# Embedding lookup, three-layer compressed interaction network and dense top layers

A Trainium2 kernel in raw Bass, and a series of changes to it. Each change is traced through the code, then its result is given.

The kernel takes 2048 samples in 16 groups of four chunks; a chunk is 32 samples by 16 embedding dimensions, or 512 columns. GpSimd gathers embeddings, TensorE transposes them into `turned` (the two halves of `hi_copy`), ScalarE moves them to `stage`, and the sync engine stores them and, together with DMAs issued by ScalarE, reloads them as `x0_diag` and `x0_pairs`. VectorE multiplies pairs of features into the four-slot ring `prod`, and TensorE accumulates layers 0, 1 and 2 in `z`. Some tiles are split: for every split but the single-tile ones (which use `half_parts`), ScalarE writes a rounded high part into `hi_parts`, VectorE or GpSimd subtracts it to give the low part, and TensorE sums three products of the parts. Counting semaphores order the engines: `prod_ready`, `hi_ready`, `hi_copied`, `lo_ready` and `slot_free` for the ring, `turned_ready`, `stage_ready` and `xt_stored` for the transposed data.

## The inputs

The reference program's inputs, by name, type and shape:

~~~text
dense_ctx: float32 [2048, 16]
ids: int32 [2048, 39]
tbl_0: float32 [12500, 16]
tbl_1: float32 [1250, 16]
tbl_2: float32 [125000, 16]
tbl_3: float32 [1000, 16]
tbl_4: float32 [125000, 16]
tbl_5: float32 [12500, 16]
tbl_6: float32 [12500, 16]
tbl_7: float32 [1250, 16]
tbl_8: float32 [1250, 16]
tbl_9: float32 [1000, 16]
tbl_10: float32 [1000, 16]
tbl_11: float32 [1000, 16]
tbl_12: float32 [1000, 16]
tbl_13: float32 [1250, 16]
tbl_14: float32 [1250, 16]
tbl_15: float32 [1000, 16]
tbl_16: float32 [125000, 16]
tbl_17: float32 [12500, 16]
tbl_18: float32 [1250, 16]
tbl_19: float32 [1250, 16]
tbl_20: float32 [12500, 16]
tbl_21: float32 [125000, 16]
tbl_22: float32 [125000, 16]
tbl_23: float32 [1000, 16]
tbl_24: float32 [1250, 16]
tbl_25: float32 [1000, 16]
tbl_26: float32 [1000, 16]
tbl_27: float32 [1000, 16]
tbl_28: float32 [1000, 16]
tbl_29: float32 [12500, 16]
tbl_30: float32 [12500, 16]
tbl_31: float32 [1000, 16]
tbl_32: float32 [1000, 16]
tbl_33: float32 [12500, 16]
tbl_34: float32 [125000, 16]
tbl_35: float32 [125000, 16]
tbl_36: float32 [1250, 16]
tbl_37: float32 [1000, 16]
tbl_38: float32 [125000, 16]
W_top1: float32 [272, 512]
b_top1: float32 [512]
W_top2: float32 [512, 256]
b_top2: float32 [256]
W_top3: float32 [256, 1]
L0_rec_w0: float32 [39, 39, 128]
L0_rec_w1: float32 [39, 64, 128]
L0_rec_w2: float32 [39, 64, 128]
L0_rec_b0: float32 [128]
L0_rec_b1: float32 [128]
L0_rec_b2: float32 [128]
~~~

## The kernel

This version passes the check below.

~~~python
import concourse.bass as bass
from concourse import mybir
from contextlib import ExitStack
F32 = mybir.dt.float32
I32 = mybir.dt.int32
F32R = mybir.dt.float32r
ALU = mybir.AluOpType
ACT = mybir.ActivationFunctionType
AXIS = mybir.AxisListType
B, F, D, P = 2048, 39, 16, 128
S = 128
HALF = S // 2
GROUPS = B // P
CHUNKS = 4
CB = P // CHUNKS
N = CB * D
DIAG = 3
T0 = 7
R0 = DIAG * F
R0_LAST = 2 * F
TX = 20
WRAP = 20
COLS = B * D
QUAD = 4
RING = 4
SL0, SLX = -(-T0 // QUAD), TX // QUAD
SLC = SL0 + 2 * SLX
L0_FIRST = range(0, T0, QUAD)
FIRST_TILE = (0, 4, 16, 8, 12)
V, G = "VectorE", "GpSimd"
SPLITS = {0: [(0, 0, 2, V)],
          1: [(0, 0, 2, G), (1, 0, 2, G), (2, 0, 2, V), (2, 3, 1, V), (3, 0, 2, V), (4, 0, 2, V)],
          2: [(0, 0, 2, G), (1, 0, 2, G), (2, 0, 2, G), (2, 3, 1, G), (3, 0, 2, G), (3, 2, 2, V),
              (4, 0, 2, G)]}
EARLY = {1: 5, 2: 4}
SPLITS_C = sum(len(SPLITS[n]) for n in SPLITS)
def lows(n, engine):
    return sum(who == engine for _, _, _, who in SPLITS[n])
LOWS_C = {who: sum(lows(n, who) for n in SPLITS) for who in (V, G)}
COPIES_C = lows(1, V) + lows(2, V)
assert lows(0, G) == 0
GATHERS_AHEAD = 20
GATHERS_AT = [range(20, 30), range(30, F), range(0, 10), range(10, 20)]
PARTS = 6
PLACES, tile = {}, 0
for n in (1, 0, 2):
    PLACES[n] = []
    for _, _, m, _ in SPLITS[n]:
        PLACES[n].append(tile % PARTS)
        tile += m if m > 1 else 0
assert all(place + m <= PARTS for n in SPLITS for (_, _, m, _), place in zip(SPLITS[n], PLACES[n]))
SPLIT_TILES = {n: [(FIRST_TILE if n else L0_FIRST)[k] + at + i
                   for k, at, m, _ in SPLITS[n] for i in range(m) if m > 1] for n in SPLITS}
PLAIN_TILES = {n: [t for t in range(TX - 1 if n else T0) if t not in SPLIT_TILES[n]] for n in SPLITS}
W_ORDER = (1, 2, 0)
W_SPLITS = {n: len(SPLIT_TILES[n]) + (n > 0) for n in SPLITS}
X0_DIAG_DMAS, X0_PAIRS_DMAS, ST_DMAS = 2 * DIAG, 3, 4
RAW_DMAS, WEIGHT_DMAS, TOP_DMAS = 2, 3, 10
H1, H2, DENSE = 512, 256, 16
DENSE_ROWS = 2 * 32 + DENSE
BT2, WT3 = 3 + H1 // P, 3 + (H1 + H2) // P
COLUMNS = WT3 + H2 // P
NB = 512
assert CB < NB < B and all(k == 0 for k, _, _, _ in SPLITS[0])
def top_order():
    steps = []
    for n in range(B // NB + 1):
        if n < B // NB:
            steps += [("h1", n, m) for m in range(H1 // P)]
        if n > 0:
            steps += [("h2", n - 1, m) for m in range(H2 // P)] + [("y", n - 1, 0)]
    return steps
TOP_ORDER = top_order()
TOP_STEPS = len(TOP_ORDER)
def last_h1(n):
    return TOP_ORDER.index(("h1", n, H1 // P - 1)) + 1
def build(nc, tables, ids, dense_t, w0f, w0s, w1, w2, small, wt1, wt1c, wt2, out):
    xt = nc.dram_tensor("x0_transposed", [F + WRAP, COLS], F32, kind="Internal").ap()
    sums = nc.dram_tensor("sums", [2, P, B], F32, kind="Internal").ap()
    ctx = ExitStack()
    with ctx:
        def sb(name, shape, dt=F32):
            return ctx.enter_context(nc.sbuf_tensor(name, shape, dt))
        def ps(name):
            return ctx.enter_context(nc.psum_tensor(name, [P, N], F32))
        def sem(name):
            return ctx.enter_context(nc.semaphore(name))
        x0_pairs = [sb(f"x0_pairs{i}", [P, TX, N]) for i in range(2)]
        x0_diag = sb("x0_diag", [P, T0 + 1, N])
        prod = sb("prod", [P, RING, QUAD, N])
        hi_parts = sb("hi_parts", [P, PARTS, N], F32R)
        lo_parts = sb("lo_parts", [P, PARTS, N], F32R)
        half_parts = sb("half_parts", [P, N], F32R)
        logit01 = sb("logit01", [P, NB])
        logit2 = sb("logit2", [P, NB])
        idx = sb("idx", [P, F], I32)
        emb = sb("emb", [P, F * D])
        stage = sb("stage", [P, CHUNKS, D // 2, CB])
        ident = sb("ident", [P, P])
        w_plain = [sb(f"w{n}_plain", [P, len(PLAIN_TILES[n]), S]) for n in SPLITS]
        w_hi = [sb(f"w{n}_hi", [P, W_SPLITS[n], S], F32R) for n in SPLITS]
        w_lo = [sb(f"w{n}_lo", [P, W_SPLITS[n], S], F32R) for n in SPLITS]
        columns = sb("columns", [P, COLUMNS])
        b0_sb, b1_sb, b2_sb = (columns[:, i:i + 1] for i in range(3))
        bt1_sb, bt2_sb, wt3_sb = (columns[:, i:j] for i, j in ((3, BT2), (BT2, WT3), (WT3, COLUMNS)))
        def early_part(first, tiles):
            return x0_pairs[1][:, first:first + 4, :].rearrange("p a n -> p (a n)")[:, 0:tiles * S]
        w0_raw, w0_swapped = early_part(0, T0)[0:R0], early_part(4, T0)[0:R0]
        w_raw = [w0_raw[:, 0:W_SPLITS[0] * S], early_part(8, W_SPLITS[1]), early_part(12, W_SPLITS[2])]
        def top_part(first, n):
            return x0_pairs[0][:, first:first + n, :].rearrange("p a n -> p (a n)")
        wt1a_sb, wt1b_sb, wt1c_sb = top_part(0, 1), top_part(1, 1), top_part(2, 1)[0:DENSE_ROWS]
        wt2_sb = top_part(3, 2).rearrange("p (t n) -> p t n", n=H2)
        dense_sb = top_part(5, 4)[0:DENSE_ROWS]
        h2_sb = top_part(9, 4).rearrange("p (i m n) -> p i m n", i=2, n=NB)
        y_sb = top_part(5, 4)[96:97]
        early01, early2 = top_part(17, 3), top_part(13, 3)
        window01, window2 = logit01[:, NB - P:], logit2[:, NB - P:]
        h1_sb = x0_diag[:].rearrange("p (i m) n -> p i m n", i=2)
        dense_parts = hi_parts[0:DENSE_ROWS, 0:B // N].rearrange("p t n -> p (t n)")
        wt1c_parts = half_parts[0:DENSE_ROWS]
        z = [ps("z0"), ps("z1"), ps("z2")]
        hi_copy = ctx.enter_context(nc.psum_tensor("hi_copy", [P, 2, N], F32))
        turned = [hi_copy[:, 0, :], hi_copy[:, 1, :]]
        direct01 = ps("direct01")
        xk1, xk2 = ps("xk1"), ps("xk2")
        xk0 = xk2
        top = [z[0], z[1], direct01, xk1, xk2, z[2]]
        swapped_in = sem("swapped_in")
        raw_in = sem("raw_in")
        w0_summed = sem("w0_summed")
        w_hi_ready = sem("w_hi_ready")
        w_split = sem("w_split")
        weights_in = sem("weights_in")
        top_weights_in = sem("top_weights_in")
        ident_zero = sem("ident_zero")
        ident_ready = sem("ident_ready")
        first_idx_in = sem("first_idx_in")
        idx_in = sem("idx_in")
        waits_held = sem("waits_held")
        gathered = sem("gathered")
        turned_ready = sem("turned_ready")
        stage_ready = sem("stage_ready")
        xt_stored = sem("xt_stored")
        x0_diag_in = sem("x0_diag_in")
        x0_pairs_in = [sem(f"x0_pairs_in{i}") for i in range(2)]
        prod_ready = sem("prod_ready")
        hi_ready = sem("hi_ready")
        hi_copied = sem("hi_copied")
        xk0_ready = sem("xk0_ready")
        lo_ready = {V: sem("lo_vector_ready"), G: sem("lo_gpsimd_ready")}
        slot_free = sem("slot_free")
        xk_ready = [sem("xk1_ready"), sem("xk2_ready")]
        direct01_ready = sem("direct01_ready")
        direct2_ready = sem("direct2_ready")
        summed01 = sem("summed01")
        summed2 = sem("summed2")
        windows_zero = sem("windows_zero")
        window01_stored = sem("window01_stored")
        window2_stored = sem("window2_stored")
        h_ready = sem("h_ready")
        h_relu = sem("h_relu")
        top_hi_ready = sem("top_hi_ready")
        top_lo_ready = sem("top_lo_ready")
        y_stored = sem("y_stored")
        def low_part(engine, layer, pos, at, m, place, copy, done):
            held, rows = prod[:, pos % RING], P if layer else R0
            if m == 1:
                hi = direct01[0:HALF] if copy else half_parts[0:HALF].bitcast(F32)
                engine.tensor_tensor(half_parts[0:HALF], held[0:HALF, at, :], hi,
                                     ALU.subtract).then_inc(done, 1)
            else:
                hi = (hi_copy[0:rows, 0:m, :] if copy else
                      hi_parts[0:rows, place:place + m, :].bitcast(F32))
                engine.tensor_tensor(lo_parts[0:rows, place:place + m, :], held[0:rows, at:at + m, :],
                                     hi, ALU.subtract).then_inc(done, 1)
        def diag_band(engine, chunk, i):
            rows = slice(i * F, (i + 1) * F)
            shifted = bass.AP(tensor=chunk.tensor, offset=chunk[i:i + F].offset,
                              ap=[[COLS, F], [DIAG * COLS, T0], [1, N]])
            engine.dma_start(x0_diag[rows, 0:T0, :], shifted).then_inc(x0_diag_in, 16)
            engine.dma_start(x0_diag[rows, T0, :], chunk[0:F]).then_inc(x0_diag_in, 16)
        def pairs_half(engine, chunk, c, half):
            src = chunk[half:half + F - 1].rearrange("(t two) n -> t two n", two=2)[:, 0, :]
            engine.dma_start(x0_pairs[c % 2][half * HALF:(half + 1) * HALF, 0:TX - 1, :],
                             src.partition_broadcast(HALF)).then_inc(x0_pairs_in[c % 2], 16)
        block = ctx.enter_context(nc.Block())
        @block.sync
        def _(sp):
            sp.dma_start(idx[:], ids[0:P, :]).then_inc(first_idx_in, 16)
            sp.dma_start(w0_swapped, w0s).then_inc(swapped_in, 16)
            sp.dma_start(w0_raw, w0f).then_inc(swapped_in, 16)
            plain = [len(PLAIN_TILES[n]) for n in (1, 2)]
            for raw, w, first in zip(w_raw[1:], (w1, w2), plain):
                sp.dma_start(raw.rearrange("p (t s) -> p t s", s=S), w[:, first:]).then_inc(raw_in, 16)
            loads = [(w_plain[1][:], w1[:, 0:plain[0]]), (w_plain[2][:], w2[:, 0:plain[1]]),
                     (columns[:], small)]
            assert len(loads) == WEIGHT_DMAS
            for dst, src in loads:
                sp.dma_start(dst, src).then_inc(weights_in, 16)
            sums_done = sp.alloc_register("sums_done")
            slots_done = sp.alloc_register("slots_done")
            def ahead(value):
                return value if isinstance(value, int) else sp.snap(value)
            def store_group(bt):
                first = ahead(bt * (P * D))
                sp.wait_ge(stage_ready, 2 * (bt + 1))
                cols = xt[:, bass.ds(first, P * D)].rearrange(
                    "f (c e n) -> f c e n", c=CHUNKS, e=2)
                for half in range(2):
                    src = stage[half:2 * F:2].rearrange("p c d b -> p c (d b)")
                    sp.dma_start(cols[0:F, :, half, :], src).then_inc(xt_stored, 16)
                    sp.dma_start(cols[F:F + WRAP, :, half, :], src[0:WRAP]).then_inc(xt_stored, 16)
            def load_chunk(bt, c):
                first = ahead(bt * (P * D) + c * N)
                sums = bt * CHUNKS + c
                slots = sums * SLC - SLC + SL0 + 1
                if not isinstance(bt, int):
                    sp.reg_mov(sums_done, sums)
                    sp.reg_mov(slots_done, slots)
                    sums, slots = sums_done, slots_done
                if c == 0:
                    sp.wait_ge(xt_stored, 16 * ST_DMAS * (bt + 1))
                if not (isinstance(bt, int) and bt == c == 0):
                    sp.wait_ge(summed2, sums)
                chunk = xt[:, bass.ds(first, N)]
                for i in range(DIAG - 1):
                    diag_band(sp, chunk, i)
                if isinstance(bt, int) and bt == c == 0:
                    sp.wait_ge(x0_diag_in, 16 * X0_DIAG_DMAS)
                else:
                    sp.wait_ge(prod_ready, slots)
                pairs_half(sp, chunk, c, 0)
                src = chunk[F - 1:F].rearrange("o n -> (o n)")
                sp.dma_start(x0_pairs[c % 2][:, TX - 1, :], src.partition_broadcast(P)
                             ).then_inc(x0_pairs_in[c % 2], 16)
            def store_window(which, bt):
                window, stored = ((window01, window01_stored), (window2, window2_stored))[which]
                cols = sums[which, :, bass.ds(ahead(bt * P), P)]
                sp.dma_start(cols, window).then_inc(stored, 16)
            def load_top():
                sp.wait_ge(prod_ready, (GROUPS * CHUNKS - 1) * SLC + SL0 + 1)
                sp.wait_ge(window01_stored, 16 * GROUPS)
                sp.wait_ge(window2_stored, 16 * GROUPS)
                loads = [
                    (wt1a_sb[0:HALF], wt1[HALF:P]), (wt1a_sb[HALF:P], wt1[0:HALF]),
                    (wt1b_sb, wt1[P:2 * P]), (wt1c_sb, wt1c),
                    (wt2_sb, wt2.rearrange("(t p) n -> p t n", p=P)), (dense_sb, dense_t),
                    (early01, sums[0, :, P:P + B - NB]), (early2, sums[1, :, P:P + B - NB]),
                    (logit01[:, 0:NB - P], sums[0, :, P + B - NB:]),
                    (logit2[:, 0:NB - P], sums[1, :, P + B - NB:]),
                ]
                assert len(loads) == TOP_DMAS
                for dst, src in loads:
                    sp.dma_start(dst, src).then_inc(top_weights_in, 16)
            store_group(0)
            sp.wait_ge(w0_summed, 2)
            sp.wait_ge(w_split, 3)
            load_chunk(0, 0)
            def group(bt, last):
                for c in range(CHUNKS):
                    if c == 0:
                        sp.wait_ge(summed01, bt * CHUNKS + 1)
                        store_window(0, bt)
                    if c == 1:
                        sp.wait_ge(summed2, bt * CHUNKS + 2)
                        store_window(1, bt)
                    if c == 2 and not last:
                        store_group(bt + 1)
                    if c < CHUNKS - 1:
                        load_chunk(bt, c + 1)
                    elif not last:
                        load_chunk(bt + 1, 0)
                    else:
                        load_top()
            sp.wait_ge(windows_zero, 1)
            with sp.Fori(0, GROUPS - 1) as bt:
                group(bt, False)
            group(GROUPS - 1, True)
            sp.wait_ge(h_relu, TOP_STEPS)
            sp.dma_start(out, y_sb).then_inc(y_stored, 16)
            sp.wait_ge(y_stored, 16)
        @block.gpsimd
        def _(pool):
            nc.gpsimd.memset(ident[:], 0.0).then_inc(ident_zero, 1)
            pool.wait_ge(ident_zero, 1)
            nc.gpsimd.affine_select(out=ident[:], in_=ident[:], compare_op=ALU.not_equal, fill=1.0,
                                    base=0, pattern=[[-1, P]], channel_multiplier=1
                                    ).then_inc(ident_ready, 1)
            def load_indices(bt):
                pool.dma_start(idx[:], ids[bass.ds(bt * P, P), :]).then_inc(idx_in, 16)
            def start_group(bt, first):
                if first:
                    pool.wait_ge(first_idx_in, 16)
                else:
                    pool.wait_ge(idx_in, 16 * bt)
                    pool.wait_ge(turned_ready, 2 * bt)
                    pool.sem_inc(waits_held, 1)
            def gather(fields):
                for f in fields:
                    nc.gpsimd.indirect_dma_start(
                        out=emb[:, f * D:(f + 1) * D], out_offset=None, in_=tables[f],
                        in_offset=bass.IndirectOffsetOnAxis(ap=idx[:, f:f + 1], axis=0),
                    ).then_inc(gathered, 16)
            def lows_of(n, chunk, done, split, pos):
                for i, (k, at, m, who) in enumerate(SPLITS[n]):
                    if who == G:
                        pool.wait_ge(hi_ready, split + i + 1)
                        if done > 0:
                            pool.wait_ge(lo_ready[G], chunk * LOWS_C[G] + done)
                        low_part(nc.gpsimd, n, pos + k, at, m, PLACES[n][i], False, lo_ready[G])
                        done += 1
                return done
            def group(bt, fields_at):
                for c in range(CHUNKS):
                    chunk = bt * CHUNKS + c
                    split, pos = len(SPLITS[0]) + chunk * SPLITS_C, SL0 + c * SLC
                    done = lows_of(1, chunk, 0, split, pos)
                    if c == 2 and len(fields_at[c]):
                        start_group(bt + 2, False)
                    gather(fields_at[c])
                    split, pos = split + len(SPLITS[1]), pos + SLX
                    if not (isinstance(bt, int) and bt == GROUPS - 1 and c == CHUNKS - 1):
                        split, pos = split + len(SPLITS[0]), pos + SL0
                    lows_of(2, chunk, done, split, pos)
                    if c == 1 and len(fields_at[2]):
                        pool.wait_ge(gathered, 16 * (bt + 2) * F)
                        pool.sem_inc(waits_held, 1)
                        load_indices(bt + 2)
            start_group(0, True)
            gather(range(F))
            pool.wait_ge(gathered, 16 * F)
            load_indices(1)
            start_group(1, False)
            gather(range(0, GATHERS_AHEAD))
            with pool.Fori(0, GROUPS - 2) as bt:
                group(bt, GATHERS_AT)
            group(GROUPS - 2, GATHERS_AT[:2] + [range(0)] * 2)
            group(GROUPS - 1, [range(0)] * CHUNKS)
        @block.vector
        def _(dve):
            dve.sem_inc(slot_free, RING)
            nc.vector.memset(window01, 0.0).then_inc(summed01, 1)
            nc.vector.memset(window2, 0.0).then_inc(windows_zero, 1)
            dve.wait_ge(swapped_in, 32)
            split = W_SPLITS[0] * S
            nc.vector.tensor_tensor(w_raw[0], w_raw[0], w0_swapped[:, 0:split], ALU.add
                                    ).then_inc(w0_summed, 1)
            nc.vector.tensor_tensor(w_plain[0][0:R0].rearrange("p t s -> p (t s)"), w0_raw[:, split:],
                                    w0_swapped[:, split:], ALU.add).then_inc(w0_summed, 1)
            for i, n in enumerate(W_ORDER):
                rows = w_raw[n].shape[0]
                dve.wait_ge(w_hi_ready, i + 1)
                nc.vector.tensor_tensor(w_lo[n][0:rows].rearrange("p t s -> p (t s)"), w_raw[n],
                                        w_hi[n][0:rows].bitcast(F32).rearrange("p t s -> p (t s)"),
                                        ALU.subtract).then_inc(w_split, 1)
            def product(slot, pos, a, xk):
                rows, n = a.shape[0], a.shape[1]
                dve.wait_ge(slot_free, slot + 1)
                nc.vector.tensor_tensor(prod[0:rows, pos % RING, 0:n, :], a,
                                        xk.unsqueeze(1).broadcast_to([rows, n, N]),
                                        ALU.mult).then_inc(prod_ready, 1)
            def subtract(late, split):
                for n, pos, copy, place, k, at, m, who in late:
                    if who == V:
                        if copy is None:
                            dve.wait_ge(hi_ready, split + 1)
                        else:
                            dve.wait_ge(hi_copied, copy + 1)
                        low_part(nc.vector, n, pos + k, at, m, place, copy is not None, lo_ready[V])
                    split += 1
                return split
            def splits_of(n, pos, slot, chunk):
                copies, here = lows(1, V) if n == 2 else 0, []
                for s, place in zip(SPLITS[n], PLACES[n]):
                    copy = chunk * COPIES_C + copies if n else None
                    copies += s[3] == V
                    if s[0] == slot:
                        here.append((n, pos, copy, place, *s))
                return here
            def products(n, copies, xk, slot, pos, late, split, chunk):
                first_tile, rows, tiles = (FIRST_TILE, P, TX) if n else (L0_FIRST, R0, T0)
                for k, first in enumerate(first_tile):
                    product(slot + k, pos + k, copies[0:rows, first:min(first + QUAD, tiles), :],
                            xk[0:rows])
                    split = subtract(late, split)
                    late = splits_of(n, pos, k, chunk)
                return late, split
            def sum01(bt, c):
                dve.wait_ge(direct01_ready, 2 * (bt * CHUNKS + c) + 2)
                if c == 0:
                    dve.wait_ge(window01_stored, 16 * (bt + 1))
                nc.vector.tensor_reduce(window01[:, c * CB:(c + 1) * CB],
                                        direct01[:].rearrange("p (d b) -> p b d", b=CB),
                                        AXIS.X, ALU.add).then_inc(summed01, 1)
            def sum2(bt, c):
                dve.wait_ge(direct2_ready, bt * CHUNKS + c + 1)
                if c == 1:
                    dve.wait_ge(window2_stored, 16 * (bt + 1))
                at = (c + CHUNKS - 1) % CHUNKS * CB
                nc.vector.tensor_reduce(window2[:, at:at + CB],
                                        z[2][:].rearrange("p (d b) -> p b d", b=CB),
                                        AXIS.X, ALU.add).then_inc(summed2, 1)
            dve.wait_ge(xk0_ready, 1)
            late, split = products(0, x0_diag, xk0, 0, 0, [], 0, 0)
            subtract(late, split)
            nc.vector.memset(z[2][:], 0.0).then_inc(summed2, 1)
            def group(bt, last):
                for c in range(CHUNKS):
                    chunk = bt * CHUNKS + c
                    slot, pos = SL0 + chunk * SLC, SL0 + c * SLC
                    split = len(SPLITS[0]) + chunk * SPLITS_C
                    copies = x0_pairs[c % 2]
                    dve.wait_ge(x0_pairs_in[c % 2],
                                16 * X0_PAIRS_DMAS * (bt * (CHUNKS // 2) + c // 2 + 1))
                    dve.wait_ge(xk_ready[0], chunk + 1)
                    late, split = products(1, copies, xk1, slot, pos, [], split, chunk)
                    slot, pos = slot + SLX, pos + SLX
                    if not (last and c == CHUNKS - 1):
                        dve.wait_ge(xk0_ready, chunk + 2)
                        late, split = products(0, x0_diag, xk0, slot, pos, late, split, chunk)
                        slot, pos = slot + SL0, pos + SL0
                    split = subtract(late, split)
                    sum2(bt, c)
                    dve.wait_ge(xk_ready[1], chunk + 1)
                    late = []
                    for k in range(SLX):
                        product(slot + k, pos + k, copies[:, FIRST_TILE[k]:FIRST_TILE[k] + QUAD, :],
                                xk2[:])
                        if k == 1:
                            sum01(bt, c)
                        split = subtract(late, split)
                        late = splits_of(2, pos, k, chunk)
                    subtract(late, split)
            with dve.Fori(0, GROUPS - 1) as bt:
                group(bt, False)
            group(GROUPS - 1, True)
            dve.wait_ge(top_hi_ready, 1)
            rows = slice(DENSE_ROWS - DENSE, DENSE_ROWS)
            nc.vector.tensor_tensor(wt1c_parts[rows], wt1c_sb[rows], wt1c_parts[rows].bitcast(F32),
                                    ALU.subtract).then_inc(top_lo_ready, 1)
            for n in range(B // NB):
                if n == 1:
                    sum2(GROUPS, 0)
                dve.wait_ge(top_hi_ready, n + 2)
                rows, cols = slice(32, 64), slice(n * NB, (n + 1) * NB)
                nc.vector.tensor_tensor(dense_parts[rows, cols], dense_sb[rows, cols],
                                        dense_parts[rows, cols].bitcast(F32),
                                        ALU.subtract).then_inc(top_lo_ready, 1)
        @block.scalar
        def _(act):
            def fill_stage(bt):
                if not (isinstance(bt, int) and bt == 0):
                    act.wait_ge(xt_stored, 16 * ST_DMAS * bt)
                for q in range(2):
                    act.wait_ge(turned_ready, 2 * bt + q + 1)
                    nc.scalar.copy(stage[0:2 * F, :, 4 * q:4 * q + 4, :].rearrange("p c d b -> p d c b"),
                                   turned[q][0:2 * F, :].rearrange("p (d c b) -> p d c b", d=4, c=CHUNKS)
                                   ).then_inc(stage_ready, 1)
            assert lows(2, V) <= 1
            def round_splits(n, some, slot, pos, used_by, chunk):
                rows = P if n else R0
                for i, ((k, at, m, who), place) in list(enumerate(zip(SPLITS[n], PLACES[n])))[some]:
                    act.wait_ge(prod_ready, slot + k + 1)
                    held = prod[0:rows, (pos + k) % RING]
                    if m == 1:
                        nc.scalar.copy(half_parts[:], held[:, at, :]).then_inc(hi_ready, 1)
                    else:
                        act.wait_ge(slot_free, RING + used_by[place + m - 1] + 1)
                        nc.scalar.copy(hi_parts[0:rows, place:place + m, :], held[:, at:at + m, :]
                                       ).then_inc(hi_ready, 1)
                        used_by.update({place + i: slot + k for i in range(m)})
                    if n and who == V:
                        copies = [s for s in SPLITS[n][0:i] if s[3] == V]
                        if m == 1:
                            nc.scalar.copy(direct01[0:HALF].bitcast(F32R), held[0:HALF, at, :]
                                           ).then_inc(hi_copied, 1)
                        else:
                            if any(s[2] == m for s in copies):
                                last = max(j for j, s in enumerate(copies) if s[2] == m)
                                act.wait_ge(lo_ready[V],
                                            len(SPLITS[0]) + chunk * LOWS_C[V] + last + 1)
                            nc.scalar.copy(hi_copy[:, 0:m, :].bitcast(F32R), held[:, at:at + m, :]
                                           ).then_inc(hi_copied, 1)
            def hand_on(layer, xk, b, slots):
                act.wait_ge(slot_free, RING + slots)
                nc.scalar.activation(xk[0:HALF], z[layer][0:HALF], ACT.Relu, bias=b[0:HALF])
                nc.scalar.activation(xk[HALF:P], z[layer][0:HALF], ACT.Relu, bias=b[0:HALF]
                                     ).then_inc(xk_ready[layer], 1)
            def chunk_columns(bt, c):
                first = bt * (P * D) + c * N
                return xt[:, bass.ds(first if isinstance(bt, int) else act.snap(first), N)]
            def load_last_band(bt, c):
                if c == 0:
                    act.wait_ge(xt_stored, 16 * ST_DMAS * (bt + 1))
                act.wait_ge(summed2, bt * CHUNKS + c)
                diag_band(nc.scalar, chunk_columns(bt, c), DIAG - 1)
            def load_second_half(bt, c):
                if c == 0:
                    act.wait_ge(xt_stored, 16 * ST_DMAS * (bt + 1))
                pairs_half(nc.scalar, chunk_columns(bt, c), c, 1)
            def copy_xk0(chunk):
                act.wait_ge(x0_diag_in, 16 * X0_DIAG_DMAS * (chunk + 1))
                nc.scalar.copy(xk0[0:R0], x0_diag[0:R0, T0, :]).then_inc(xk0_ready, 1)
            def direct_0():
                nc.scalar.activation(direct01[HALF:P], z[0][HALF:P], ACT.Relu, bias=b0_sb[HALF:P]
                                     ).then_inc(direct01_ready, 1)
            def direct_2(chunk, slots):
                act.wait_ge(slot_free, RING + slots)
                act.wait_ge(summed2, chunk + 1)
                nc.scalar.activation(z[2][:], z[2][:], ACT.Relu, bias=b2_sb
                                     ).then_inc(direct2_ready, 1)
            act.wait_ge(raw_in, 16 * RAW_DMAS)
            for n in W_ORDER:
                if n == 0:
                    act.wait_ge(w0_summed, 1)
                nc.scalar.copy(w_hi[n][0:w_raw[n].shape[0]].rearrange("p t s -> p (t s)"), w_raw[n]
                               ).then_inc(w_hi_ready, 1)
            act.wait_ge(weights_in, 16 * WEIGHT_DMAS)
            fill_stage(0)
            act.wait_ge(xt_stored, 16 * ST_DMAS)
            act.wait_ge(w0_summed, 2)
            act.wait_ge(w_split, 3)
            diag_band(nc.scalar, chunk_columns(0, 0), DIAG - 1)
            copy_xk0(0)
            pairs_half(nc.scalar, chunk_columns(0, 0), 0, 1)
            for (k, at, m, _), place in zip(SPLITS[0], PLACES[0]):
                act.wait_ge(prod_ready, k + 1)
                nc.scalar.copy(hi_parts[0:R0, place:place + m, :], prod[0:R0, k, at:at + m, :]
                               ).then_inc(hi_ready, 1)
            hand_on(0, xk1, b0_sb, SL0)
            direct_0()
            load_last_band(0, 1)
            def group(bt, last):
                before = SL0 + bt * CHUNKS * SLC
                used_by = {place + i: before - SLX + k for (k, _, m, _), place
                           in zip(SPLITS[2], PLACES[2]) if m > 1 for i in range(m)}
                for c in range(CHUNKS):
                    chunk = bt * CHUNKS + c
                    slot, pos = SL0 + chunk * SLC, SL0 + c * SLC
                    act.wait_ge(prod_ready, slot + 1)
                    if c < CHUNKS - 1:
                        load_second_half(bt, c + 1)
                    elif not last:
                        load_second_half(bt + 1, 0)
                    round_splits(1, slice(0, EARLY[1]), slot, pos, used_by, chunk)
                    direct_2(chunk, slot)
                    if not (last and c == CHUNKS - 1):
                        copy_xk0(chunk + 1)
                    round_splits(1, slice(EARLY[1], None), slot, pos, used_by, chunk)
                    slot, pos = slot + SLX, pos + SLX
                    if not (last and c == CHUNKS - 1):
                        round_splits(0, slice(0, None), slot, pos, used_by, chunk)
                        act.wait_ge(prod_ready, slot + SL0)
                    hand_on(1, xk2, b1_sb, slot)
                    nc.scalar.activation(direct01[0:HALF], z[1][HALF:P], ACT.Relu, bias=b1_sb[HALF:P]
                                         ).then_inc(direct01_ready, 1)
                    if c + 2 < CHUNKS:
                        load_last_band(bt, c + 2)
                    elif not last:
                        load_last_band(bt + 1, c + 2 - CHUNKS)
                    if last and c == CHUNKS - 1:
                        round_splits(2, slice(0, None), slot, pos, used_by, chunk)
                    else:
                        slot, pos = slot + SL0, pos + SL0
                        round_splits(2, slice(0, EARLY[2]), slot, pos, used_by, chunk)
                        hand_on(0, xk1, b0_sb, slot)
                        act.wait_ge(summed01, chunk + 2)
                        direct_0()
                        if c == 1 and not last:
                            fill_stage(bt + 1)
                            act.wait_ge(stage_ready, 2 * (bt + 2))
                        round_splits(2, slice(EARLY[2], None), slot, pos, used_by, chunk)
            with act.Fori(0, GROUPS - 1) as bt:
                group(bt, False)
            group(GROUPS - 1, True)
            act.wait_ge(top_weights_in, 16 * TOP_DMAS)
            act.wait_ge(slot_free, RING + SLC * CHUNKS * GROUPS)
            nc.scalar.copy(wt1c_parts, wt1c_sb).then_inc(top_hi_ready, 1)
            for n in range(B // NB):
                cols = slice(n * NB, (n + 1) * NB)
                nc.scalar.copy(dense_parts[:, cols], dense_sb[:, cols]).then_inc(top_hi_ready, 1)
                if n == 0:
                    direct_2(GROUPS * CHUNKS, SLC * CHUNKS * GROUPS)
            for step, (kind, n, m) in enumerate(TOP_ORDER):
                act.wait_ge(h_ready, step + 1)
                acc = top[step % len(top)]
                if kind == "h1":
                    nc.scalar.activation(h1_sb[:, n % 2, m, :], acc[:], ACT.Relu,
                                         bias=bt1_sb[:, m:m + 1]).then_inc(h_relu, 1)
                elif kind == "h2":
                    nc.scalar.activation(h2_sb[:, n % 2, m, :], acc[:], ACT.Relu,
                                         bias=bt2_sb[:, m:m + 1]).then_inc(h_relu, 1)
                else:
                    nc.scalar.copy(y_sb[:, n * NB:(n + 1) * NB], acc[0:1, :]).then_inc(h_relu, 1)
        @block.tensor
        def _(pe):
            def transpose_group(bt):
                pe.wait_ge(gathered, 16 * F * (bt + 1))
                if not (isinstance(bt, int) and bt == 0):
                    pe.wait_ge(stage_ready, 2 * bt)
                for d in range(D // 2):
                    ins = nc.tensor.transpose(turned[d // 4][0:2 * F, d % 4 * P:(d % 4 + 1) * P],
                                              emb[:, d:F * D:D // 2], ident[:])
                    if d % 4 == 3:
                        ins.then_inc(turned_ready, 1)
            def plain_part(n, t, i, held, first, last):
                rows = P if n else R0_LAST if t + i == T0 - 1 else R0
                w = w_plain[n][0:rows, PLAIN_TILES[n].index(t + i), :]
                return nc.tensor.matmul(z[n][:], w, held[0:rows, i, :], start=first, stop=last)
            def split_part(n, t, s, place, lows, first, last):
                _, at, m, who = s
                hi, lo = w_hi[n], w_lo[n]
                pe.wait_ge(lo_ready[who], lows[who] + 1)
                if m == 1:
                    terms = [(lo[:, W_SPLITS[n] - 1, :], half_parts[:]),
                             (hi[:, W_SPLITS[n] - 1, :], half_parts[:])]
                else:
                    terms = []
                    for i in range(m):
                        j = SPLIT_TILES[n].index(t + at + i)
                        rows = P if n else R0
                        p_hi, p_lo = hi_parts[0:rows, place + i, :], lo_parts[0:rows, place + i, :]
                        w_h, w_l = hi[0:rows, j, :], lo[0:rows, j, :]
                        terms += [(w_l, p_hi), (w_h, p_lo), (w_h, p_hi)]
                for i, (w, x) in enumerate(terms):
                    ins = nc.tensor.matmul(z[n][:], w, x, start=(first and i == 0),
                                           stop=(last and i == len(terms) - 1))
                return ins
            def layer(n, slot, pos, lows):
                first_tile = FIRST_TILE if n else L0_FIRST
                last_slot = len(first_tile) - 1
                for k, t in enumerate(first_tile):
                    held = prod[:, (pos + k) % RING]
                    here = [s for s in zip(SPLITS[n], PLACES[n]) if s[0][0] == k]
                    places = range(QUAD if n else min(QUAD, T0 - t))
                    plain = [i for i in places
                             if not any(at <= i < at + m for (_, at, m, _), _ in here)]
                    pe.wait_ge(prod_ready, slot + k + 1)
                    for i in plain:
                        ins = plain_part(n, t, i, held, k == 0 and i == plain[0],
                                         k == last_slot and not here and i == plain[-1])
                    for i, (s, place) in enumerate(here):
                        ins = split_part(n, t, s, place, lows, False,
                                         k == last_slot and i == len(here) - 1)
                        lows[s[3]] = lows[s[3]] + 1
                    ins.then_inc(slot_free, 1)
            def layer0(slot, pos, lows):
                pe.wait_ge(prod_ready, slot + SL0)
                held = prod[:, (pos + SL0 - 1) % RING]
                t = L0_FIRST[SL0 - 1]
                for i in range(T0 - t):
                    plain_part(0, t, i, held, i == 0, False)
                for i in range(QUAD):
                    if L0_FIRST[0] + i not in SPLIT_TILES[0]:
                        plain_part(0, L0_FIRST[0], i, prod[:, pos % RING], False, False)
                for i, (s, place) in enumerate(zip(SPLITS[0], PLACES[0])):
                    ins = split_part(0, 0, s, place, lows, False, i == len(SPLITS[0]) - 1)
                    lows[s[3]] = lows[s[3]] + 1
                ins.then_inc(slot_free, SL0)
            pe.wait_ge(ident_ready, 1)
            transpose_group(0)
            pe.wait_ge(w0_summed, 2)
            pe.wait_ge(w_split, 3)
            pe.wait_ge(weights_in, 16 * WEIGHT_DMAS)
            layer0(0, 0, {V: 0, G: 0})
            def group(bt, last):
                for c in range(CHUNKS):
                    chunk = bt * CHUNKS + c
                    slot, pos = SL0 + chunk * SLC, SL0 + c * SLC
                    lows = {V: len(SPLITS[0]) + chunk * LOWS_C[V], G: chunk * LOWS_C[G]}
                    pe.wait_ge(direct01_ready, 2 * chunk + 1)
                    layer(1, slot, pos, lows)
                    slot, pos = slot + SLX, pos + SLX
                    if not (last and c == CHUNKS - 1):
                        layer0(slot, pos, lows)
                        slot, pos = slot + SL0, pos + SL0
                    if c == 1 and not last:
                        transpose_group(bt + 1)
                    pe.wait_ge(summed2, chunk + 2)
                    layer(2, slot, pos, lows)
            with pe.Fori(0, GROUPS - 1) as bt:
                group(bt, False)
            group(GROUPS - 1, True)
            pe.wait_ge(top_weights_in, 16 * TOP_DMAS)
            pe.wait_ge(summed01, GROUPS * CHUNKS + 1)
            pe.wait_ge(summed2, GROUPS * CHUNKS + 1)
            pe.wait_ge(direct01_ready, 2 * GROUPS * CHUNKS)
            for step, (kind, n, m) in enumerate(TOP_ORDER):
                acc = top[step % len(top)]
                if step == len(top) - 1:
                    pe.wait_ge(summed2, GROUPS * CHUNKS + 2)
                if step >= len(top):
                    pe.wait_ge(h_relu, step - len(top) + 1)
                cols, rows = slice(n * NB, (n + 1) * NB), slice(m * P, (m + 1) * P)
                if kind == "h1":
                    of_chunk = (logit01, logit2) if n == B // NB - 1 else (
                        early01[:, cols], early2[:, cols])
                    terms = [(wt1a_sb[:, rows], of_chunk[0][:]), (wt1b_sb[:, rows], of_chunk[1][:]),
                             (wt1c_parts[:, rows], dense_parts[:, cols])]
                elif kind == "h2":
                    pe.wait_ge(h_relu, last_h1(n))
                    terms = [(wt2_sb[:, k, rows], h1_sb[:, n % 2, k, :]) for k in range(H1 // P)]
                else:
                    pe.wait_ge(h_relu, step)
                    terms = [(wt3_sb[:, k:k + 1], h2_sb[:, n % 2, k, :]) for k in range(H2 // P)]
                for k, (w, x) in enumerate(terms):
                    if kind == "h1" and k == len(terms) - 1:
                        pe.wait_ge(top_lo_ready, n + 2)
                    ins = nc.tensor.matmul(acc[0:w.shape[1]], w, x, start=(k == 0),
                                           stop=(k == len(terms) - 1))
                ins.then_inc(h_ready, 1)
def kernel(**inputs):
    import numpy as np
    import concourse.bacc as bacc
    from concourse.bass_utils import run_bass_kernel_spmd
    raw = {k: np.asarray(v) for k, v in inputs.items()}
    h = np.arange(F)
    w0 = raw["L0_rec_w0"]
    w0f = np.zeros((R0, T0, S), w0.dtype)
    w0s = np.zeros((R0, T0, S), w0.dtype)
    for j in range(F // 2 + 1):
        t, rows = j // DIAG, slice(j % DIAG * F, (j % DIAG + 1) * F)
        w0f[rows, t] = w0[h, (h + j) % F]
        if j > 0:
            w0s[rows, t] = w0[(h + j) % F, h]
    def by_tile(w, n):
        rows = w.reshape(F * HALF, S)
        tiles = [rows[t * P:(t + 1) * P] for t in PLAIN_TILES[n] + SPLIT_TILES[n]]
        tiles.append(np.concatenate([rows[(TX - 1) * P:]] * 2))
        return np.ascontiguousarray(np.stack(tiles, axis=1))
    def thrice(rows):
        out = np.zeros((DENSE_ROWS, rows.shape[1]), rows.dtype)
        for first in (0, 32, 64):
            out[first:first + DENSE] = rows
        return out
    arrays = {f"in_tbl_{f}": raw[f"tbl_{f}"] for f in range(F)}
    arrays.update(
        in_ids=raw["ids"],
        in_dense_t=thrice(raw["dense_ctx"].T),
        in_wt1c=thrice(raw["W_top1"][2 * P:]),
        in_w0f=w0f.reshape(R0, T0 * S),
        in_w0s=w0s.reshape(R0, T0 * S),
        in_w1=by_tile(raw["L0_rec_w1"], 1),
        in_w2=by_tile(raw["L0_rec_w2"], 2),
        in_small=np.concatenate([raw[k].reshape(-1, P) for k in (
            "L0_rec_b0", "L0_rec_b1", "L0_rec_b2", "b_top1", "b_top2", "W_top3")]).T.copy(),
        in_wt1=raw["W_top1"],
        in_wt2=raw["W_top2"],
    )
    nc = bacc.Bacc("TRN2", target_bir_lowering=False, num_devices=1)
    aps = {k: nc.dram_tensor(k, a.shape, mybir.dt.from_np(a.dtype), kind="ExternalInput").ap()
           for k, a in arrays.items()}
    out = nc.dram_tensor("out_y", (1, B), F32, kind="ExternalOutput").ap()
    names = ["ids", "dense_t", "w0f", "w0s", "w1", "w2", "small", "wt1", "wt1c", "wt2"]
    build(nc, [aps[f"in_tbl_{f}"] for f in range(F)], *(aps["in_" + k] for k in names), out)
    r = run_bass_kernel_spmd(nc, [arrays], core_ids=[0])
    return r.results[0]["out_y"].reshape(B, 1)
~~~

## The check

Each version is built for the chip and then run in the instruction-level simulator with its race detector on. The run must end, and the outputs must be finite and agree with the reference within bounds. A version can fail by a data race (a PSUM bank conflict among them), a semaphore race, a deadlock, NaN or inf, wrong values, a read of memory that it has not written, or a refusal by the build. The simulator fills memory that was never written with NaN and refuses most reads of bytes that still belong to an earlier tile.

## Change 1, to the kernel above

~~~diff
--- before.py
+++ after.py
@@ -28,17 +28,17 @@
 L0_FIRST = range(0, T0, QUAD)
 FIRST_TILE = (0, 4, 16, 8, 12)
 V, G = "VectorE", "GpSimd"
-SPLITS = {0: [(0, 0, 2, V)],
+SPLITS = {0: [(0, 0, 4, V)],
           1: [(0, 0, 2, G), (1, 0, 2, G), (2, 0, 2, V), (2, 3, 1, V), (3, 0, 2, V), (4, 0, 2, V)],
-          2: [(0, 0, 2, G), (1, 0, 2, G), (2, 0, 2, G), (2, 3, 1, G), (3, 0, 2, G), (3, 2, 2, V),
+          2: [(0, 0, 2, G), (1, 0, 2, G), (2, 0, 2, G), (2, 3, 1, G), (3, 0, 2, G), (3, 2, 2, G),
               (4, 0, 2, G)]}
 EARLY = {1: 5, 2: 4}
 SPLITS_C = sum(len(SPLITS[n]) for n in SPLITS)
 def lows(n, engine):
     return sum(who == engine for _, _, _, who in SPLITS[n])
 LOWS_C = {who: sum(lows(n, who) for n in SPLITS) for who in (V, G)}
-COPIES_C = lows(1, V) + lows(2, V)
-assert lows(0, G) == 0
+COPIES_C = lows(1, V)
+assert lows(0, G) == lows(2, V) == 0
 GATHERS_AHEAD = 20
 GATHERS_AT = [range(20, 30), range(30, F), range(0, 10), range(10, 20)]
 PARTS = 6
@@ -46,6 +46,8 @@
 for n in (1, 0, 2):
     PLACES[n] = []
     for _, _, m, _ in SPLITS[n]:
+        if tile % PARTS + m > PARTS:
+            tile = 0
         PLACES[n].append(tile % PARTS)
         tile += m if m > 1 else 0
 assert all(place + m <= PARTS for n in SPLITS for (_, _, m, _), place in zip(SPLITS[n], PLACES[n]))
@@ -61,7 +63,7 @@
 BT2, WT3 = 3 + H1 // P, 3 + (H1 + H2) // P
 COLUMNS = WT3 + H2 // P
 NB = 512
-assert CB < NB < B and all(k == 0 for k, _, _, _ in SPLITS[0])
+assert CB < NB < B and len(SPLITS[0]) == 1
 def top_order():
     steps = []
     for n in range(B // NB + 1):
@@ -371,9 +373,9 @@
                     split += 1
                 return split
             def splits_of(n, pos, slot, chunk):
-                copies, here = lows(1, V) if n == 2 else 0, []
+                copies, here = 0, []
                 for s, place in zip(SPLITS[n], PLACES[n]):
-                    copy = chunk * COPIES_C + copies if n else None
+                    copy = chunk * COPIES_C + copies if n == 1 else None
                     copies += s[3] == V
                     if s[0] == slot:
                         here.append((n, pos, copy, place, *s))
@@ -423,15 +425,11 @@
                     split = subtract(late, split)
                     sum2(bt, c)
                     dve.wait_ge(xk_ready[1], chunk + 1)
-                    late = []
                     for k in range(SLX):
                         product(slot + k, pos + k, copies[:, FIRST_TILE[k]:FIRST_TILE[k] + QUAD, :],
                                 xk2[:])
                         if k == 1:
                             sum01(bt, c)
-                        split = subtract(late, split)
-                        late = splits_of(2, pos, k, chunk)
-                    subtract(late, split)
             with dve.Fori(0, GROUPS - 1) as bt:
                 group(bt, False)
             group(GROUPS - 1, True)
@@ -457,7 +455,6 @@
                     nc.scalar.copy(stage[0:2 * F, :, 4 * q:4 * q + 4, :].rearrange("p c d b -> p d c b"),
                                    turned[q][0:2 * F, :].rearrange("p (d c b) -> p d c b", d=4, c=CHUNKS)
                                    ).then_inc(stage_ready, 1)
-            assert lows(2, V) <= 1
             def round_splits(n, some, slot, pos, used_by, chunk):
                 rows = P if n else R0
                 for i, ((k, at, m, who), place) in list(enumerate(zip(SPLITS[n], PLACES[n])))[some]:
@@ -470,8 +467,8 @@
                         nc.scalar.copy(hi_parts[0:rows, place:place + m, :], held[:, at:at + m, :]
                                        ).then_inc(hi_ready, 1)
                         used_by.update({place + i: slot + k for i in range(m)})
-                    if n and who == V:
-                        copies = [s for s in SPLITS[n][0:i] if s[3] == V]
+                    if n == 1 and who == V:
+                        copies = [s for s in SPLITS[1][0:i] if s[3] == V]
                         if m == 1:
                             nc.scalar.copy(direct01[0:HALF].bitcast(F32R), held[0:HALF, at, :]
                                            ).then_inc(hi_copied, 1)
@@ -524,10 +521,10 @@
             diag_band(nc.scalar, chunk_columns(0, 0), DIAG - 1)
             copy_xk0(0)
             pairs_half(nc.scalar, chunk_columns(0, 0), 0, 1)
-            for (k, at, m, _), place in zip(SPLITS[0], PLACES[0]):
-                act.wait_ge(prod_ready, k + 1)
-                nc.scalar.copy(hi_parts[0:R0, place:place + m, :], prod[0:R0, k, at:at + m, :]
-                               ).then_inc(hi_ready, 1)
+            assert len(SPLITS[0]) == 1
+            (k, at, m, _), = SPLITS[0]
+            act.wait_ge(prod_ready, k + 1)
+            nc.scalar.copy(hi_parts[0:R0, 0:m, :], prod[0:R0, k, at:at + m, :]).then_inc(hi_ready, 1)
             hand_on(0, xk1, b0_sb, SL0)
             direct_0()
             load_last_band(0, 1)
@@ -567,10 +564,9 @@
                         hand_on(0, xk1, b0_sb, slot)
                         act.wait_ge(summed01, chunk + 2)
                         direct_0()
-                        if c == 1 and not last:
-                            fill_stage(bt + 1)
-                            act.wait_ge(stage_ready, 2 * (bt + 2))
                         round_splits(2, slice(EARLY[2], None), slot, pos, used_by, chunk)
+                    if c == 1 and not last:
+                        fill_stage(bt + 1)
             with act.Fori(0, GROUPS - 1) as bt:
                 group(bt, False)
             group(GROUPS - 1, True)
@@ -651,13 +647,9 @@
                 t = L0_FIRST[SL0 - 1]
                 for i in range(T0 - t):
                     plain_part(0, t, i, held, i == 0, False)
-                for i in range(QUAD):
-                    if L0_FIRST[0] + i not in SPLIT_TILES[0]:
-                        plain_part(0, L0_FIRST[0], i, prod[:, pos % RING], False, False)
-                for i, (s, place) in enumerate(zip(SPLITS[0], PLACES[0])):
-                    ins = split_part(0, 0, s, place, lows, False, i == len(SPLITS[0]) - 1)
-                    lows[s[3]] = lows[s[3]] + 1
-                ins.then_inc(slot_free, SL0)
+                s, = SPLITS[0]
+                split_part(0, 0, s, PLACES[0][0], lows, False, True).then_inc(slot_free, SL0)
+                lows[s[3]] = lows[s[3]] + 1
             pe.wait_ge(ident_ready, 1)
             transpose_group(0)
             pe.wait_ge(w0_summed, 2)
~~~

The change makes layer 0 one four-tile split, hands layer 2's VectorE split to GpSimd, packs `PLACES` without wrapping, and moves `fill_stage(bt + 1)` to the chunk's end, dropping its `stage_ready` wait. Two things are to be checked: whether the `hi_parts` places of the four-tile split are free when rewritten, and whether `fill_stage`'s reads of `turned` are ordered before the next writes of `hi_copy`.

`PLACES` comes to [0, 2, 4, 0, 0, 2] for layer 1, [0] for layer 0 and [4, 0, 2, 4, 4, 0, 2] for layer 2. Before the four-tile copy ScalarE waits for `RING + used_by[place + m - 1] + 1`, and index 3 holds layer 1's fifth slot. Places 0 and 1 were last used by its fourth slot, and `slot_free` rises slot by slot, so all four places are free.

`fill_stage(bt + 1)` reads both halves of `hi_copy` at the end of chunk 1, and its two copies raise `stage_ready`. The next writer is chunk 2's split `(2, 0, 2, V)`, also on ScalarE and across both halves. Its `copies` list is empty, so it takes no `lo_ready[V]` wait.

By then ScalarE has waited for `prod_ready` up to the chunk's third slot and for `slot_free` through chunk 1's layer 2. Those counts depend on the layer 2 `hi_parts` copies, which ScalarE issues before the two stage reads. No awaited count includes the reads' completion, and issue order does not supply it, so the write of `hi_copy` races with the read.

Verdict: it fails with a data race.

Result: the version failed with a data race.

~~~text
RaceCondition: Single-core race (core 0)
WRITE(hi_copy) without proper synchronization with prior op READ(hi_copy) which is Activation instruction #74, but this WRITE is only synchronized with Activation instructions through #73.
Prior Instruction I-2010 : ACT TensorCopy wait:S[turned_ready]>=R[Activation_tmp_2007] out=[dt.float32@stage_set:[[1024, 78], [32, 4], [256, 4], [1, 32]]] in=[dt.float32@hi_copy_set:[[1024, 78], [1, 512]]]  update:S[stage_ready]++1
Current Instruction I-2042 : ACT TensorCopy out=[dt.float32r@hi_copy_set:[[1024, 128], [1, 1024]]] in=[dt.float32@prod_set:[[8192, 128], [1, 1024]]]  update:S[hi_copied]++1
~~~

## Change 2, to the kernel above

~~~diff
--- before.py
+++ after.py
@@ -28,11 +28,14 @@
 L0_FIRST = range(0, T0, QUAD)
 FIRST_TILE = (0, 4, 16, 8, 12)
 V, G = "VectorE", "GpSimd"
-SPLITS = {0: [(0, 0, 2, V)],
-          1: [(0, 0, 2, G), (1, 0, 2, G), (2, 0, 2, V), (2, 3, 1, V), (3, 0, 2, V), (4, 0, 2, V)],
-          2: [(0, 0, 2, G), (1, 0, 2, G), (2, 0, 2, G), (2, 3, 1, G), (3, 0, 2, G), (3, 2, 2, V),
-              (4, 0, 2, G)]}
+SPLITS = {0: [(0, 0, 2, V), (0, 2, 2, V)],
+          1: [(0, 0, 2, V), (1, 0, 2, V), (2, 0, 2, G), (2, 3, 1, V), (3, 0, 2, V), (4, 0, 2, V)],
+          2: [(0, 0, 2, G), (1, 0, 2, G), (2, 0, 2, G), (2, 3, 1, G), (3, 0, 2, G), (4, 0, 2, G)]}
 EARLY = {1: 5, 2: 4}
+def splits_in(n, k):
+    return [s for s in SPLITS[n] if s[0] == k]
+BEHIND = {1: False, 2: True}
+assert all(splits_in(n, k) for n in (1, 2) for k in range(5))
 SPLITS_C = sum(len(SPLITS[n]) for n in SPLITS)
 def lows(n, engine):
     return sum(who == engine for _, _, _, who in SPLITS[n])
@@ -211,7 +214,7 @@
                     src = stage[half:2 * F:2].rearrange("p c d b -> p c (d b)")
                     sp.dma_start(cols[0:F, :, half, :], src).then_inc(xt_stored, 16)
                     sp.dma_start(cols[F:F + WRAP, :, half, :], src[0:WRAP]).then_inc(xt_stored, 16)
-            def load_chunk(bt, c):
+            def load_chunk(bt, c, store=False):
                 first = ahead(bt * (P * D) + c * N)
                 sums = bt * CHUNKS + c
                 slots = sums * SLC - SLC + SL0 + 1
@@ -226,6 +229,8 @@
                 chunk = xt[:, bass.ds(first, N)]
                 for i in range(DIAG - 1):
                     diag_band(sp, chunk, i)
+                if store:
+                    store_group(bt + 1)
                 if isinstance(bt, int) and bt == c == 0:
                     sp.wait_ge(x0_diag_in, 16 * X0_DIAG_DMAS)
                 else:
@@ -265,10 +270,8 @@
                     if c == 1:
                         sp.wait_ge(summed2, bt * CHUNKS + 2)
                         store_window(1, bt)
-                    if c == 2 and not last:
-                        store_group(bt + 1)
                     if c < CHUNKS - 1:
-                        load_chunk(bt, c + 1)
+                        load_chunk(bt, c + 1, c == 2 and not last)
                     elif not last:
                         load_chunk(bt + 1, 0)
                     else:
@@ -627,24 +630,30 @@
                     ins = nc.tensor.matmul(z[n][:], w, x, start=(first and i == 0),
                                            stop=(last and i == len(terms) - 1))
                 return ins
-            def layer(n, slot, pos, lows):
-                first_tile = FIRST_TILE if n else L0_FIRST
-                last_slot = len(first_tile) - 1
-                for k, t in enumerate(first_tile):
+            def split_parts(n, k, lows):
+                for s, place in zip(SPLITS[n], PLACES[n]):
+                    if s[0] == k:
+                        ins = split_part(n, FIRST_TILE[k], s, place, lows, False,
+                                         s is SPLITS[n][-1])
+                        lows[s[3]] = lows[s[3]] + 1
+                ins.then_inc(slot_free, 1)
+            def layer(n, slot, pos, lows, turn=None, turn_at=None):
+                last_slot = len(FIRST_TILE) - 1
+                for k, t in enumerate(FIRST_TILE):
                     held = prod[:, (pos + k) % RING]
-                    here = [s for s in zip(SPLITS[n], PLACES[n]) if s[0][0] == k]
-                    places = range(QUAD if n else min(QUAD, T0 - t))
-                    plain = [i for i in places
-                             if not any(at <= i < at + m for (_, at, m, _), _ in here)]
+                    plain = [i for i in range(QUAD)
+                             if not any(at <= i < at + m for _, at, m, _ in splits_in(n, k))]
                     pe.wait_ge(prod_ready, slot + k + 1)
                     for i in plain:
-                        ins = plain_part(n, t, i, held, k == 0 and i == plain[0],
-                                         k == last_slot and not here and i == plain[-1])
-                    for i, (s, place) in enumerate(here):
-                        ins = split_part(n, t, s, place, lows, False,
-                                         k == last_slot and i == len(here) - 1)
-                        lows[s[3]] = lows[s[3]] + 1
-                    ins.then_inc(slot_free, 1)
+                        plain_part(n, t, i, held, k == 0 and i == plain[0], False)
+                    if k == turn_at:
+                        transpose_group(turn)
+                    if not BEHIND[n]:
+                        split_parts(n, k, lows)
+                    elif k > 0:
+                        split_parts(n, k - 1, lows)
+                if BEHIND[n]:
+                    split_parts(n, last_slot, lows)
             def layer0(slot, pos, lows):
                 pe.wait_ge(prod_ready, slot + SL0)
                 held = prod[:, (pos + SL0 - 1) % RING]
@@ -675,10 +684,11 @@
                     if not (last and c == CHUNKS - 1):
                         layer0(slot, pos, lows)
                         slot, pos = slot + SL0, pos + SL0
+                    pe.wait_ge(summed2, chunk + 2)
                     if c == 1 and not last:
-                        transpose_group(bt + 1)
-                    pe.wait_ge(summed2, chunk + 2)
-                    layer(2, slot, pos, lows)
+                        layer(2, slot, pos, lows, bt + 1, 1)
+                    else:
+                        layer(2, slot, pos, lows)
             with pe.Fori(0, GROUPS - 1) as bt:
                 group(bt, False)
             group(GROUPS - 1, True)
~~~

The change redistributes the splits, runs layer 2's split matmuls one slot behind its plain ones with `transpose_group` among them, and moves `store_group` into `load_chunk`. Two things are to be checked: whether `turned` is written only after all reads of `hi_copy` and without a circular wait through `fill_stage`, and whether the delayed `slot_free` increments still let `product` and `round_splits` advance.

TensorE writes `turned` in chunk 1's layer 2, after the plain matmuls of k = 1. Layer 2 has no VectorE split, so that chunk's users of `hi_copy` are layer 1's four two-tile VectorE splits, and `split_part` has waited for each one's `lo_ready[V]`. The wait for `stage_ready` covers the previous group's reads. `transpose_group` needs only `gathered` and that count, neither of which waits for `fill_stage(bt + 1)`. ScalarE reaches `fill_stage` after four layer 2 splits, whose products go up to the third slot, and after the wait for `summed01`; none of these needs a slot later than layer 0's to be free. The kept wait for `2 * (bt + 2)` precedes chunk 2's writes.

Layer 2 now releases slot k after the plain matmuls of k + 1. While TensorE waits for product k, slots through k - 2 are free, and `product` needs k - 4 because `RING` is 4. `round_splits` reuses the places of slots 0 and 1 for slots 3 and 4; those are released at k = 1 and k = 2. All five increments come, in order. `store_group(bt + 1)` stands between `load_chunk`'s waits for `summed2` and `prod_ready`, and itself waits only for chunk 1's stage fill.

Verdict: it passes the check.

Result: the version passed the check.

## Change 3, to the kernel above

~~~diff
--- before.py
+++ after.py
@@ -61,7 +61,7 @@
 BT2, WT3 = 3 + H1 // P, 3 + (H1 + H2) // P
 COLUMNS = WT3 + H2 // P
 NB = 512
-assert CB < NB < B and all(k == 0 for k, _, _, _ in SPLITS[0])
+assert CB < NB < B and len(SPLITS[0]) == 1
 def top_order():
     steps = []
     for n in range(B // NB + 1):
@@ -524,10 +524,10 @@
             diag_band(nc.scalar, chunk_columns(0, 0), DIAG - 1)
             copy_xk0(0)
             pairs_half(nc.scalar, chunk_columns(0, 0), 0, 1)
-            for (k, at, m, _), place in zip(SPLITS[0], PLACES[0]):
-                act.wait_ge(prod_ready, k + 1)
-                nc.scalar.copy(hi_parts[0:R0, place:place + m, :], prod[0:R0, k, at:at + m, :]
-                               ).then_inc(hi_ready, 1)
+            assert len(SPLITS[0]) == 1
+            (k, at, m, _), = SPLITS[0]
+            act.wait_ge(prod_ready, k + 1)
+            nc.scalar.copy(hi_parts[0:R0, 0:m, :], prod[0:R0, k, at:at + m, :]).then_inc(hi_ready, 1)
             hand_on(0, xk1, b0_sb, SL0)
             direct_0()
             load_last_band(0, 1)
@@ -651,13 +651,9 @@
                 t = L0_FIRST[SL0 - 1]
                 for i in range(T0 - t):
                     plain_part(0, t, i, held, i == 0, False)
-                for i in range(QUAD):
-                    if L0_FIRST[0] + i not in SPLIT_TILES[0]:
-                        plain_part(0, L0_FIRST[0], i, prod[:, pos % RING], False, False)
-                for i, (s, place) in enumerate(zip(SPLITS[0], PLACES[0])):
-                    ins = split_part(0, 0, s, place, lows, False, i == len(SPLITS[0]) - 1)
-                    lows[s[3]] = lows[s[3]] + 1
-                ins.then_inc(slot_free, SL0)
+                s, = SPLITS[0]
+                split_part(0, 0, s, PLACES[0][0], lows, False, True).then_inc(slot_free, SL0)
+                lows[s[3]] = lows[s[3]] + 1
             pe.wait_ge(ident_ready, 1)
             transpose_group(0)
             pe.wait_ge(w0_summed, 2)
~~~

The change replaces the loops over layer 0's splits in ScalarE's prologue and in `layer0` with code for a single split, leaving `SPLITS` and `PLACES` as they were. Two things are to be checked: whether the prologue writes the `hi_parts` places that `low_part` and `split_part` read, and whether `layer0` adds every tile of `range(T0)` to `z[0]`.

The loop `for n in (1, 0, 2):` starts `tile` at 0, and layer 1's five two-tile splits bring it to 10. Layer 0's place is therefore 10 % 6 = 4, and `PLACES[0]` is [4]. The new prologue copies into `hi_parts[0:R0, 0:m, :]`, which is places 0 and 1, and raises `hi_ready` to 1. The `subtract` inside VectorE's prologue call of `products` waits for that 1 and enters `low_part` with place 4 from `splits_of`. There it reads `hi_parts[0:rows, place:place + m, :]`, places 4 and 5. ScalarE's later copies stand behind `hand_on`, which waits for layer 0 to finish, so nothing has written those places. VectorE reads memory that was never written.

`layer0` holds a second fault. Its plain loop adds tiles 4, 5 and 6 and the split adds tiles 0 and 1, so tiles 2 and 3 never reach `z[0]`. That would show only in the values. The unwritten read is met first, because TensorE's `split_part` waits for the `lo_ready[V]` that this same `low_part` raises.

Verdict: it reads memory that it has not written, or goes out of bounds.

Result: the version read memory that it had not written, or went out of bounds.

~~~text
RuntimeError: Attempt to read data for sbuf tensor hi_parts (id: 10) accessed memory that's uninitialized
~~~

## Change 4, to the kernel above

~~~diff
--- before.py
+++ after.py
@@ -61,7 +61,7 @@
 BT2, WT3 = 3 + H1 // P, 3 + (H1 + H2) // P
 COLUMNS = WT3 + H2 // P
 NB = 512
-assert CB < NB < B and all(k == 0 for k, _, _, _ in SPLITS[0])
+assert CB < NB < B and len(SPLITS[0]) == 1
 def top_order():
     steps = []
     for n in range(B // NB + 1):
@@ -651,13 +651,9 @@
                 t = L0_FIRST[SL0 - 1]
                 for i in range(T0 - t):
                     plain_part(0, t, i, held, i == 0, False)
-                for i in range(QUAD):
-                    if L0_FIRST[0] + i not in SPLIT_TILES[0]:
-                        plain_part(0, L0_FIRST[0], i, prod[:, pos % RING], False, False)
-                for i, (s, place) in enumerate(zip(SPLITS[0], PLACES[0])):
-                    ins = split_part(0, 0, s, place, lows, False, i == len(SPLITS[0]) - 1)
-                    lows[s[3]] = lows[s[3]] + 1
-                ins.then_inc(slot_free, SL0)
+                s, = SPLITS[0]
+                split_part(0, 0, s, PLACES[0][0], lows, False, True).then_inc(slot_free, SL0)
+                lows[s[3]] = lows[s[3]] + 1
             pe.wait_ge(ident_ready, 1)
             transpose_group(0)
             pe.wait_ge(w0_summed, 2)
~~~

The change reduces the end of `layer0` to one `split_part` call that carries the `slot_free` increment, removing the plain loop over the first quad, and asserts that `SPLITS[0]` has one entry. Two things are to be checked: whether the `slot_free` increment of `SL0` follows every read of both held `prod` slots, and whether the remaining matmuls add every tile of `range(T0)` to `z[0]`.

`layer0` waits for `prod_ready` at slot + 2 and then issues plain matmuls on `held`, the second slot. The first slot is read by ScalarE's copy into `hi_parts` and by VectorE's `low_part`. `subtract` waits for `hi_ready` before it calls `low_part`, and `split_part` waits for the `lo_ready[V]` that `low_part` raises; its own operands are `hi_parts` and `lo_parts`. The Trainium skill, in "TensorE: Matmul & The Clock Gate", states that matmuls complete in program order. The increment of 2 on the last matmul therefore follows every read of both slots.

`SPLITS[0]` is still `[(0, 0, 2, V)]`, so the assertion holds, `SPLIT_TILES[0]` is [0, 1] and `PLAIN_TILES[0]` is [2, 3, 4, 5, 6]. The remaining plain loop covers `range(T0 - t)` from t = 4: tiles 4, 5 and 6. With split tiles 0 and 1 that is five of seven. Tiles 2 and 3 have weights and products, but no matmul takes them. By `t, rows = j // DIAG, ...` they hold offsets j = 6 to 11 of 0 to 19. `z[0]` lacks those pairs and feeds both the output sum and layer 1, so the run ends with finite, wrong values.

Verdict: it gives wrong values.

Result: the version gave wrong values.

~~~text
output 0 (2048, 1): relative error 1.960e-01 (under 2e-2 is asked for); farthest at (1076, 0): 21.822107315063477 for 40.6823616027832
~~~
